# A change to a kernel

A Trainium2 kernel in Tile. Each change is traced through the code before it is run; then its result is given, and at the end why.

## The inputs

From the reference program:

~~~python
kernel_name = 'mk_flamingo_gated_d2_seqx_r4_b9f3e1'
~~~

The reference program's inputs, by name, type and shape:

~~~text
x: float32 [32, 112, 256]
ctx_512: float32 [32, 375, 128]
g_xattn: float32 [2]
g_ffn: float32 [2]
L0_xattn_Wq: float32 [256, 256]
L0_xattn_bq: float32 [256]
L0_xattn_Wk: float32 [128, 256]
L0_xattn_bk: float32 [256]
L0_xattn_Wv: float32 [128, 256]
L0_xattn_bv: float32 [256]
L0_xattn_Wo: float32 [256, 256]
L0_xattn_bo: float32 [256]
L0_ffn_wf: float32 [256, 256]
L0_ffn_uf: float32 [256, 256]
L0_ffn_bf: float32 [256]
L0_ffn_wi: float32 [256, 256]
L0_ffn_ui: float32 [256, 256]
L0_ffn_bi: float32 [256]
L0_ffn_wc: float32 [256, 256]
L0_ffn_uc: float32 [256, 256]
L0_ffn_bc: float32 [256]
L0_ffn_wo: float32 [256, 256]
L0_ffn_uo: float32 [256, 256]
L0_ffn_bo: float32 [256]
L0_ffn_in_c: float32 [256]
L1_xattn_Wq: float32 [256, 1024]
L1_xattn_Wk: float32 [128, 1024]
L1_xattn_Wv: float32 [128, 1024]
L1_xattn_Wo: float32 [1024, 256]
L1_xattn_bo: float32 [256]
L1_ffn_centroids: float32 [64, 256]
L1_ffn_expert_biases: float32 [64]
L1_ffn_Ws_up: float32 [256, 128]
L1_ffn_Ws_down: float32 [128, 256]
L1_ffn_W_up: float32 [64, 256, 128]
L1_ffn_W_down: float32 [64, 128, 256]
~~~

## The kernel

This version passes the check below. Parts that the changes do not touch are left out, as marked.

~~~python
from collections import deque
from contextlib import ExitStack
from functools import partial
from itertools import islice
import concourse.bass as bass
import concourse.tile as tile
from concourse import mybir
from concourse._compat import with_exitstack
from concourse.masks import make_identity
F32 = mybir.dt.float32
F32R = mybir.dt.float32r
BF = mybir.dt.bfloat16
I32 = mybir.dt.int32
AF = mybir.ActivationFunctionType
ALU = mybir.AluOpType
AX = mybir.AxisListType
ET = mybir.EngineType
PSUM = bass.MemoryType.PSUM
DRAM = bass.MemoryType.DRAM
B, S, D = 32, 112, 256
LKV, LKP, DC = 375, 376, 128
NH = 16
KC, NKC = 125, 3
G = 4
NG = B // G
GT = G * S
INNER = 1024
E, F, TOPK = 64, 128, 8
EPS = 1e-5
MAGIC = 0x5F3759DF
REPLACED = -3.0e38
XR, C_W, C_POS, C_TOK = 273, 256, 264, 272
NT = (B * S * TOPK - E) // 128 + E
NONE = float(1 << 20)
C_BQ, C_BK, C_BV, C_INC, C_BG = 0, 2, 4, 6, 8
R_BO0, R_BOF, R_BO1, R_EB, R_G = 0, 256, 512, 768, 832
NROW = 836
@with_exitstack
def flamingo_kernel(ctx: ExitStack, tc: tile.TileContext, a: dict, out: bass.AP):
    nc = tc.nc
    const = ctx.enter_context(tc.tile_pool(name="const", bufs=1))
    small = ctx.enter_context(tc.tile_pool(name="small", bufs=4))
    dram = ctx.enter_context(tc.tile_pool(name="dram", bufs=1, space=DRAM))
    ident = const.tile([128, 128], F32, tag="ident", name="ident")
    make_identity(nc, ident)
    cols = const.tile([128, 14], F32, tag="cols", name="cols")
    nc.sync.dma_start(cols, a["cols"])
    rows = const.tile([S, NROW], F32, tag="rows", name="rows")
    nc.scalar.dma_start(rows, a["rows"].partition_broadcast(S))
    tg = const.tile([S, 4], F32, tag="tg", name="tg")
    nc.scalar.activation(tg, rows[:, R_G : R_G + 4], AF.Tanh)
    xd = dram.tile([B, S, D], F32, tag="xd", name="xd")
    x2d = dram.tile([B, S, D], F32, tag="x2d", name="x2d")
    def inverse_std(var, n, tag):
        v = small.tile([S, n], F32, tag="rs_v", name=f"rs_v_{tag}")
        y = small.tile([S, n], F32, tag="rs_y", name=f"rs_y_{tag}")
        t = small.tile([S, n], F32, tag="rs_t", name=f"rs_t_{tag}")
# ... lines 58 to 63 left out
        for _ in range(3):
# ... lines 65 to 71 left out
    def at_once(steps):
        while True:
            try:
                next(steps)
            except StopIteration as e:
                return e.value
    def row_stats(x4, tag):
        mv = small.tile([S, G, 2], F32, tag="mv", name=f"mv_{tag}")
        for j in range(G):
            st = small.tile([S, 6], F32, tag="bn", name=f"bn_{tag}_{j}")
            nc.vector.bn_stats(st, x4[:, j, :])
            nc.vector.bn_aggr(mv[:, j, :], st)
            yield
        rstd = at_once(inverse_std(mv[:, :, 1], G, tag))
        yield
        return mv, rstd
    def split(hi, lo, src, scale=None):
        if scale is None:
            nc.scalar.copy(hi, src)
            nc.vector.tensor_tensor(lo, src, hi.bitcast(F32), ALU.subtract)
        else:
            nc.scalar.activation(hi, src, AF.Copy, scale=scale)
            nc.vector.scalar_tensor_tensor(lo, src, scale, hi.bitcast(F32), ALU.mult, ALU.subtract)
    class Fill:
        def __init__(self, *names):
            self.queues = {n: deque() for n in names}
            self.order = deque(names)
        def add(self, name, pieces):
            self.queues[name].append(pieces)
        def one(self, name):
            q = self.queues[name]
            while q:
                try:
                    next(q[0])
                    return True
                except StopIteration:
                    q.popleft()
            return False
        def step(self, n=1, name=None):
            for _ in range(n):
                if name:
                    self.one(name)
                    continue
                for _ in range(len(self.order)):
                    self.order.rotate(-1)
                    if self.one(self.order[-1]):
                        break
        def drain(self, name=None):
            names = [name] if name else self.order
            while any(self.queues[m] for m in names):
                for m in names:
                    self.one(m)
    def iota(t, pattern, up=0):
        nc.gpsimd.iota(t, pattern=pattern, base=0, channel_multiplier=up,
                       allow_small_or_imprecise_dtypes=True)
    cent = const.tile([128, 2, E], F32, tag="cent", name="cent")
    nc.scalar.dma_start(cent, a["centT"].rearrange("(c p) e -> p c e", p=128))
    line = const.tile([128, 128], F32, tag="line", name="line")
    iota(line, [[1, 128]])
    part = const.tile([128, 1], F32, tag="part", name="part")
    iota(part, [[0, 1]], 1)
    before = const.tile([S, S], BF, tag="before", name="before")
    nc.vector.tensor_scalar(before, line[:S, :S], part[:S], None, ALU.is_gt)
    ones = const.tile([128, 128], F32, tag="ones", name="ones")
    nc.vector.memset(ones, 1.0)
    onesb = const.tile([S, S], BF, tag="onesb", name="onesb")
    nc.vector.memset(onesb, 1.0)
    tok0 = const.tile([S, G], F32, tag="tok0", name="tok0")
    iota(tok0, [[S * TOPK, G]], TOPK)
    tri = const.tile([E, E], F32, tag="tri", name="tri")
    nc.vector.tensor_scalar(tri, line[:E, :E], part[:E], None, ALU.is_ge)
    xbuf = dram.tile([NT * 128, XR], F32, tag="xbuf", name="xbuf")
    ybuf = dram.tile([B * S * TOPK, D], F32, tag="ybuf", name="ybuf")
    xTd = dram.tile([NG, 128, 2, GT], F32, tag="xTd", name="xTd")
    ti = const.tile([E, NT], F32, tag="ti", name="ti")
    iota(ti, [[1, NT]])
    past = const.tile([E, NT], F32, tag="past", name="past")
    nc.vector.memset(past, 0.0)
    zero = const.tile([E, E], F32, tag="zero", name="zero")
    nc.vector.memset(zero, 0.0)
    routing = {"count": zero[:1], "blocks": zero[:1], "col": zero[:, :1], "off": zero[:1]}
    def scatter(group, *args, **kw):
        ins = nc.gpsimd.indirect_dma_start(*args, **kw).ins
        tc.declare_no_dep(ins, group=group, reason="each row is written once")
        tc.add_to_no_dep_group(group, ins)
    def route(g, x4, pool, psum):
        mv, rstd = yield from row_stats(x4, f"e{g}")
        row = pool.tile([S, G, XR], F32, tag="row", name=f"row_{g}", bufs=2)
        for j in range(G):
# ... lines 161 to 165 left out
        xT = pool.tile([128, 2, GT], F32, tag="xTe", name=f"xTe_{g}")
# ... lines 167 to 182 left out
        biased = pool.tile([S, G, E], F32, tag="biased", name=f"biased_{g}")
        rest = pool.tile([S, G, E], F32, tag="rest", name=f"rest_{g}")
        aff = pool.tile([S, G, E], F32, tag="aff", name=f"aff_{g}")
        mask = pool.tile([S, G, E], BF, tag="mask", name=f"mask_{g}")
# ... lines 187 to 191 left out
        for j in range(G):
            top = small.tile([S, TOPK], F32, tag="top", name=f"top_{g}_{j}")
# ... lines 194 to 199 left out
        count, blocks, col, off = (routing[n] for n in ("count", "blocks", "col", "off"))
        def line_tile(name, dtype=F32, shape=(1, E), bufs=1):
            return small.tile(list(shape), dtype, tag=name, name=f"{name}_{g}", bufs=bufs)
# ... lines 203 to 211 left out
        routing["blocks"] = line_tile("blocks", bufs=2)
        nc.vector.tensor_copy(routing["blocks"], up)
        yield
        nc.tensor.matmul(pc[:, 1, :1], routing["blocks"], ones[:1, :1], start=True, stop=True)
# ... lines 216 to 231 left out
        nc.vector.tensor_tensor(m3[:, 2], pc[:1, 3, :], routing["blocks"], ALU.subtract)
        nc.vector.scalar_tensor_tensor(m3[:, 2], m3[:, 2], 128.0, off, ALU.mult, ALU.subtract)
        has = line_tile("has")
        nc.vector.tensor_tensor(has, routing["blocks"], blocks, ALU.is_gt)
# ... lines 236 to 243 left out
        nc.tensor.matmul(pr, before, mask, start=False, stop=False, **kw)
# ... lines 245 to 250 left out
        rank = pool.tile([S, G, E], F32, tag="biased", name=f"rank_{g}")
# ... lines 252 to 255 left out
        slot = pool.tile([S, G, E], F32, tag="rest", name=f"slot_{g}")
# ... lines 257 to 267 left out
        w = pool.tile([S, G, TOPK], F32, tag="w", name=f"w_{g}")
        for j in range(G):
            for k in range(TOPK):
                junk = small.tile([S, E], F32, tag="junk", name=f"junk_{g}_{j}_{k}", bufs=2)
# ... lines 272 to 277 left out
        nc.scalar.activation(w, w, AF.Exp, scale=-1.0)
        nc.vector.tensor_scalar(w, w, 1.0, None, ALU.add)
        nc.vector.reciprocal(w, w)
        tot = small.tile([S, G], F32, tag="wtot", name=f"wtot_{g}")
        nc.vector.tensor_reduce(tot, w, AX.X, ALU.add)
        yield
        nc.vector.tensor_scalar(tot, tot, 1e-8, None, ALU.add)
        nc.vector.reciprocal(tot, tot)
        nc.vector.tensor_tensor(
            row[:, :, C_W : C_W + TOPK], w, tot.unsqueeze(2).to_broadcast([S, G, TOPK]), ALU.mult
        )
        pos = pool.tile([S, G, TOPK], I32, tag="pos", name=f"pos_{g}", bufs=2)
# ... lines 290 to 301 left out
    qkd = [dram.tile([4, 128, 2, G, DC], F32, tag=f"qkd{i}", name=f"qkd{i}") for i in range(2)]
    wvod = [dram.tile([128, NH, D], F32, tag=f"wvod{i}", name=f"wvod{i}") for i in range(2)]
    xTd0 = dram.tile([B, 128, 2, S], F32, tag="xTd0", name="xTd0")
    kd = [dram.tile([6, 2, 128, LKP], BF, tag=f"kd{i}", name=f"kd{i}") for i in range(2)]
    qd = [dram.tile([2, 6, 128, GT], BF, tag=f"qd{i}", name=f"qd{i}") for i in range(2)]
    RP = 96
    CH = (128, 128, LKV - 256)
    MANUAL = {ET.PE, ET.DVE, ET.Activation, ET.Pool}
    PM = 3
    STACK = 2
    def layer0(rp, ps_g):
        with ExitStack() as ph:
            wp = ph.enter_context(tc.tile_pool(name="w0", bufs=1))
            pool = ph.enter_context(tc.tile_pool(name="a0", bufs=2))
            ps_s = ph.enter_context(tc.tile_pool(name="ps_s0", bufs=2, space=PSUM))
            ps_t = ph.enter_context(tc.tile_pool(name="ps_t0", bufs=2, space=PSUM))
            ps_m = ph.enter_context(tc.tile_pool(name="ps_m0", bufs=2, space=PSUM))
            ps_u = ph.enter_context(tc.tile_pool(name="ps_u0", bufs=1, space=PSUM))
            order = ph.enter_context(ExitStack())
            order.enter_context(tc.manual_schedule(engines=MANUAL))
            def psum(shape, name, dtype=F32):
                return ps_m.tile(shape, dtype, tag="m", name=name)
            x4s = {}
            def load_x(g):
                x4s[g] = pool.tile([S, G, D], F32, tag="x4", name=f"x4_{g}", bufs=3)
                nc.sync.dma_start(x4s[g], a["x"][g * G : (g + 1) * G].rearrange("b s d -> s b d"))
            cTs = {}
            def load_context(b):
                raw = pool.tile([DC, LKP], F32, tag="raw", name=f"raw0_{b}", bufs=2)
                nc.sync.dma_start(raw, a["ctxT"][:, b, :])
                cT = [pool.tile([DC, LKP], F32R, tag=f"cT{i}", name=f"c0T{i}_{b}") for i in range(2)]
                nc.gpsimd.tensor_copy(cT[0], raw)
                nc.gpsimd.tensor_tensor(cT[1], raw, cT[0].bitcast(F32), ALU.subtract)
                cTs[b] = cT
            load_context(0)
            load_x(0)
            def weights(name, n, width, split_up, queue=nc.sync, pool=wp):
                raw = pool.tile([128, n, width], F32, tag=name, name=f"{name}_raw")
                queue.dma_start(raw, a[name].rearrange("(c p) m -> p c m", p=128))
                if not split_up:
                    return raw
                parts = [wp.tile([128, n, width], F32R, tag=f"{name}{i}", name=f"{name}_{i}") for i in range(2)]
                split(parts[0], parts[1], raw)
                return parts
# ... lines 346 to 354 left out
            hcols = rp.tile([128, 14], F32, tag="hcols", name="hcols")
            nc.vector.tensor_scalar(hcols, cols, 0.5, None, ALU.mult)
            qcols = wp.tile([128, 2], F32, tag="qcols", name="qcols")
            nc.vector.tensor_scalar(qcols, cols[:, C_BQ : C_BQ + 2], 0.25, None, ALU.mult)
            identb = wp.tile([S, S], BF, tag="identb", name="identb")
            nc.vector.tensor_copy(identb, ident[:S, :S])
            gbo = wp.tile([S, D], F32, tag="gbo0", name="gbo0")
            pb = psum([S, D], "pb")
            for c in range(2):
                bv = pool.tile([128, S], F32, tag="bv", name=f"bv{c}")
# ... lines 365 to 370 left out
            pad = wp.tile([128, XR], F32, tag="pad", name="pad")
            nc.vector.memset(pad, 0.0)
            nc.vector.memset(pad[:, C_TOK : C_TOK + 1], NONE)
            def clear(b):
                i0, i1 = b * NT // B, (b + 1) * NT // B
                tc.keep_in_program_order(
                    nc.sync.dma_start(
                        xbuf[i0 * 128 : i1 * 128].rearrange("(n p) r -> p n r", p=128),
                        pad.unsqueeze(1).to_broadcast([128, i1 - i0, XR]),
                    )
                )
            fill = Fill("keys", "recurrence", "queries", "fold")
            between = Fill("maxima", "parts", "rows", "steps")
            def betweens(n):
                for _ in range(n):
                    for name in between.order:
                        between.one(name)
            def normed(x, n, tag, xn):
                mv = small.tile([S, n, 2], F32, tag=f"mv{n}", name=f"mv_{tag}")
                st = small.tile([S, n, 6], F32, tag=f"bn{n}", name=f"bn_{tag}")
# ... lines 391 to 404 left out
            NK = 6
            kbufs = []
            for i in range(NK):
                t = wp.tile([RP + 3, 8, LKP], BF, tag=f"kstack{i}", name=f"kstack{i}")
# ... lines 409 to 411 left out
            def three(hi_mid_lo, src, bias, name, then=None):
# ... lines 413 to 415 left out
                def others():
                    rest = pool.tile([128, n], F32, tag=f"rest{n}", name=f"rest_{name}", bufs=1)
                    nc.vector.scalar_tensor_tensor(rest, src, bias, p[0], ALU.add, ALU.subtract)
                    yield
                    nc.vector.tensor_copy(p[1], rest)
                    yield
                    nc.vector.tensor_tensor(p[2], rest, p[1], ALU.subtract)
                    yield
                    if then:
                        then()
                between.add("parts", others())
            def stack_keys(b, half):
                t = kbufs[(2 * b + half) % NK]
                nc.sync.dma_start(
                    t[:RP].rearrange("p h n -> p (h n)"),
                    kd[b % 2][:, half].rearrange("s (d h) n -> s d (h n)", h=8),
                )
                kstacks[b, half] = t
            def stack_queries(b, half):
                t = pool.tile([RP + 3, 8, S], BF, tag="qstack", name=f"qstack_{b}_{half}", bufs=6)
                nc.sync.dma_start(
                    t[:RP],
                    qd[b // G % 2][half, :, :, b % G * S : (b % G + 1) * S].rearrange(
                        "s (d h) n -> (s d) h n", h=8
                    ),
                )
                qstacks[b, half] = t
            def keys_values(b):
                cT = cTs.pop(b)
                kp = pool.tile([128, 3, 2, LKP], BF, tag="kp", name=f"kp_{b}", bufs=1)
                def store():
                    for s0, n in ((0, 3), (3, 2), (5, 1)):
                        nc.sync.dma_start(
                            kd[b % 2][s0 : s0 + n].rearrange("s c p n -> p (s c) n"),
                            kp[:, :n].rearrange("p s c n -> p (s c) n"),
                        )
# ... lines 452 to 463 left out
                v_ = pool.tile([128, NKC, D], F32, tag="v", name=f"v_{b}", bufs=3)
# ... lines 465 to 477 left out
            def query_rows(g):
                xn = pool.tile([S, G, D], F32, tag="xn", name=f"xn0_{g}", bufs=1)
                x4 = x4s[g]
                yield from normed(lambda j: x4[:, j, :], G, f"q{g}", xn)
                xns[g] = xn
            def queries(g):
# ... lines 484 to 486 left out
                xT = pool.tile([128, 2, GT], F32, tag="xT", name=f"x0T_{g}", bufs=1)
# ... lines 488 to 496 left out
                qp = pool.tile([128, 2, 3, GT], BF, tag="qp", name=f"qp_{g}", bufs=1)
                def store(c):
                    for s0, n, i in ((0, 3, 0), (3, 2, 1), (5, 1, 2)):
                        nc.sync.dma_start(
                            qd[g % 2][c, s0 : s0 + n].rearrange("s p n -> p s n"),
                            qp[:, c, i].unsqueeze(1).to_broadcast([128, n, GT]),
                        )
# ... lines 504 to 515 left out
            state = wp.tile([128, 2, S], F32, tag="c0", name="c0")
# ... lines 517 to 523 left out
            def step_rows(t0):
                xn = pool.tile([S, 2, D], F32, tag="xnr", name=f"xnr_{t0}", bufs=2)
                x4 = x4s[t0 // G]
                yield from normed(lambda j: x4[:, (t0 + j) % G, :], 2, f"r{t0}", xn)
                rns[t0] = xn
            def recur(t0):
# ... lines 530 to 532 left out
                xT = rp.tile([128, 2, 2, S], F32, tag="xTr", name=f"xTr_{t0}", bufs=2)
# ... lines 534 to 543 left out
                def advance(gates, c, new):
                    nc.vector.scalar_tensor_tensor(
                        gates[:, 0, :], gates[:, 1, :], 1.0, gates[:, 0, :], ALU.add, ALU.mult
                    )
                    nc.vector.scalar_tensor_tensor(
                        gates[:, 2, :], gates[:, 2, :], 1.0, c, ALU.add, ALU.mult
                    )
                    nc.vector.scalar_tensor_tensor(
                        new, gates[:, 2, :], 0.5, gates[:, 0, :], ALU.mult, ALU.add
                    )
                pending = None
                for j in range(2):
                    t = t0 + j
                    c = rec["c"]
                    new = rp.tile([128, 2, S], F32, tag="c", name=f"c_{t}", bufs=2)
                    for m in range(2):
                        pg = ps_g.tile([128, 3, S], F32, tag="g", name=f"pg_{t}_{m}")
# ... lines 561 to 579 left out
                        gates = rp.tile([128, 3, S], F32, tag="gates", name=f"gates_{t}_{m}", bufs=2)
# ... lines 581 to 589 left out
            def fold():
                def load(name, hg, n):
                    t = pool.tile([128, 2, n], F32, tag=name, name=f"{name}_{hg}", bufs=1)
                    nc.sync.dma_start(
                        t, a[name].rearrange("(c p) m -> p c m", p=128)[:, 2 * hg : 2 * hg + 2]
                    )
                    return t
                for hg in range(4):
# ... lines 598 to 600 left out
                    for odd in range(2):
# ... lines 602 to 609 left out
                        f = [
                            pool.tile([128, 2, 2, DC], F32R, tag=f"fold{i}", name=f"fqk{i}_{hg}_{odd}", bufs=1)
# ... lines 612 to 622 left out
                        f = [
                            pool.tile([128, 2, D], F32R, tag=f"fold{i}", name=f"fvo{i}_{hg}_{odd}", bufs=1)
# ... lines 625 to 633 left out
            def scores(b, h):
                half = h // 8
                if h % 8 == 0:
                    nmaxs[b, half] = small.tile([S, 8], F32, tag="nmax", name=f"nmax0_{b}_{half}")
                ps = ps_s.tile([S, LKP], F32, tag="s", name=f"ps0_{b}_{h}")
                nc.tensor.matmul(
                    ps, qstacks[b, half][:RP, h % 8], kstacks[b, half][:RP, h % 8],
                    start=True, stop=True,
                )
                nc.vector.tensor_reduce(
                    nmaxs[b, half][:, h % 8 : h % 8 + 1], ps[:, :LKV], AX.X, ALU.max, negate=True
                )
            def maxima(b, half):
                nmax = nmaxs.pop((b, half))
                n3 = small.tile([S, 3, 8], BF, tag="n3", name=f"n3_{b}_{half}")
                rest = small.tile([S, 8], F32, tag="nrest", name=f"nrest_{b}_{half}")
                def parts():
                    nc.vector.tensor_copy(n3[:, 0], nmax)
                    yield
                    nc.vector.tensor_tensor(rest, nmax, n3[:, 0], ALU.subtract)
                    yield
                    nc.vector.tensor_copy(n3[:, 1], rest)
                    yield
                    nc.vector.tensor_tensor(n3[:, 2], rest, n3[:, 1], ALU.subtract)
                    yield
# ... lines 659 to 664 left out
                mT = pool.tile([24, S], BF, tag="mT", name=f"mT_{b}_{half}")
                nc.scalar.copy(mT, pm)
                nc.sync.dma_start(qstacks[b, half][RP:], mT)
            def exponentials(b, hq, kc):
# ... lines 669 to 671 left out
                pt = ps_t.tile([128, GT], F32, tag="t", name=f"pt0_{b}_{hq}_{kc}")
# ... lines 673 to 679 left out
                pT = pool.tile([128, GT], F32, tag="pT", name=f"pT_{b}_{hq}_{kc}", bufs=8)
                nc.scalar.activation(pT[:n], pt[:n], AF.Exp)
                pTs[b, hq, kc] = pT
                if kc == 1:
                    accs[b, hq] = pool.tile([128, GT], F32, tag="acc", name=f"acc_{b}_{hq}", bufs=5)
# ... lines 685 to 687 left out
            def attend(b, half, kc):
                if half == 0 and kc == 0:
                    pus[b] = ps_u.tile([128, 2, 2, S], F32, tag="u", name=f"pu0_{b}")
# ... lines 691 to 701 left out
            def finish(b):
                u = pool.tile([128, 4, S], F32, tag="usb", name=f"usb_{b}", bufs=1)
# ... lines 704 to 710 left out
                z = pool.tile([128, GT], F32, tag="z", name=f"z_{b}", bufs=1)
# ... lines 712 to 717 left out
                inv = small.tile([S, NH], F32, tag="inv", name=f"inv0_{b}")
# ... lines 719 to 727 left out
                o = pool.tile([S, 2, 4, 2, 16], F32, tag="o", name=f"o_{b}", bufs=1)
# ... lines 729 to 740 left out
                oT = pool.tile([128, 2, S], F32, tag="oT", name=f"oT_{b}", bufs=1)
# ... lines 742 to 752 left out
            def run(it):
                for _ in it:
                    between.drain("parts")
# ... lines 756 to 774 left out
            PLAN = ("queries", "keys", "queries", "keys", "keys", "keys")
# ... lines 776 to 836 left out
            def rest():
                fill.drain()
                run(last)
            return rest, rec
    def recurrence_output(g, pool, psum, w, x4):
        wot, cterm = w
        xT = pool.tile([128, G, 2, S], F32, tag="xn", name=f"xTo_{g}", bufs=1)
        nc.sync.dma_start(xT, xTd0[g * G : (g + 1) * G].rearrange("b p c s -> p b c s"))
        for j in range(G):
# ... lines 846 to 848 left out
            h = pool.tile([S, D], F32, tag="h0", name=f"h0_{g}_{j}", bufs=1)
# ... lines 850 to 855 left out
    def attention1(rest, rec, rec_pools):
        with ExitStack() as ph:
            wp = ph.enter_context(tc.tile_pool(name="wvo", bufs=1))
            wvo = [wp.tile([128, NH, D], F32R, tag=f"wvo{i}", name=f"wvo{i}") for i in range(2)]
            gbo = wp.tile([S, D], F32, tag="gbo", name="gbo")
            nc.vector.tensor_scalar(gbo, rows[:, R_BO1 : R_BO1 + D], tg[:, 1:2], None, ALU.mult)
            wot = wp.tile([128, 2, D], F32, tag="wot", name="wot")
            cterm = wp.tile([S, D], F32, tag="cterm", name="cterm")
            cpool = ph.enter_context(tc.tile_pool(name="c1", bufs=2))
            xgs, xTs, cts, qks, qs = {}, {}, {}, {}, {}
            def context(b):
                raw = cpool.tile([DC, LKP], F32, tag="rawT", name=f"rawT_{b}", bufs=1)
                nc.sync.dma_start(raw, a["ctxT"][:, b, :])
                rawn = cpool.tile([KC, NKC, DC], F32, tag="rawN", name=f"rawN_{b}", bufs=1)
                nc.sync.dma_start(rawn, a["ctx"][b].rearrange("(c p) d -> p c d", p=KC))
                cT = [cpool.tile([DC, LKP], F32R, tag=f"cT{i}", name=f"cT{i}_{b}", bufs=6) for i in range(2)]
                cN = [cpool.tile([KC, NKC, DC], F32R, tag=f"cN{i}", name=f"cN{i}_{b}", bufs=6) for i in range(2)]
                for t, r in ((cT, raw), (cN, rawn)):
                    nc.gpsimd.tensor_copy(t[0], r)
                    nc.gpsimd.tensor_tensor(t[1], r, t[0].bitcast(F32), ALU.subtract)
                cts[b] = (cT, cN)
            def load_x(g):
                xgs[g] = cpool.tile([S, G, D], F32, tag="xg", name=f"xg_{g}")
                nc.sync.dma_start(xgs[g], xd[g * G : (g + 1) * G].rearrange("b s d -> s b d"))
            def load_qk(k):
                qks[k] = [cpool.tile([128, 2, G, DC], F32R, tag=f"qk{i}", name=f"qk{i}_{k}") for i in range(2)]
                for i in range(2):
                    nc.sync.dma_start(qks[k][i].bitcast(F32), qkd[i][k % 4])
            context(0)
            load_x(0)
            uot = cpool.tile([128, 2, D], F32, tag="qk0", name="uot")
# ... lines 887 to 896 left out
            cfin = wp.tile([128, 2, S], F32, tag="cfin", name="cfin")
            nc.vector.tensor_copy(cfin, rec["c"])
            rec_pools.close()
            pool = ph.enter_context(tc.tile_pool(name="a1", bufs=2))
            rpool = ph.enter_context(tc.tile_pool(name="route", bufs=1))
            ps_s = ph.enter_context(tc.tile_pool(name="ps_s", bufs=3, space=PSUM))
            ps_t = ph.enter_context(tc.tile_pool(name="ps_t", bufs=2, space=PSUM))
            ps_m = ph.enter_context(tc.tile_pool(name="ps_m", bufs=1, space=PSUM))
            ps_o = ph.enter_context(tc.tile_pool(name="ps_o", bufs=1, space=PSUM))
            def psum_t(shape, name):
                return ps_t.tile(shape, F32, tag="t", name=name)
            fill = deque()
            def step(n=1):
                for _ in range(n):
                    while fill:
                        try:
                            next(fill[0])
                            break
                        except StopIteration:
                            fill.popleft()
            def prepare(g):
# ... lines 918 to 920 left out
                xn = pool.tile([S, G, D], F32, tag="xn", name=f"xn_{g}", bufs=1)
# ... lines 922 to 930 left out
                xT = [pool.tile([128, 2, GT], F32R, tag=f"xT{i}", name=f"xT{i}_{g}") for i in range(2)]
# ... lines 932 to 941 left out
            def queries(k, j):
                w, xT = qks[k], xTs[k // 4]
                pq = ps_m.tile([128, GT], F32, tag="m", name=f"pq_{k}_{j}")
# ... lines 945 to 951 left out
                q = [pool.tile([128, GT], F32R, tag=f"q{i}", name=f"q{i}_{k}_{j}", bufs=7) for i in range(2)]
# ... lines 953 to 955 left out
            class Item:
                def __init__(self, n):
                    self.n, self.k, self.b4 = n, n // 4, n % 4
                    self.g, self.hg = n // 16, n // 4 % 4
                    self.b = self.g * G + self.b4
                    self.p = pool.tile([S, G, LKP], F32, tag="p", name=f"p_{n}")
                    self.nmax = small.tile([S, 4], F32, tag="nmax", name=f"nmax_{n}")
                    self.tot = small.tile([S, 4], F32, tag="tot", name=f"tot_{n}")
                    self.inv = small.tile([S, 4], F32, tag="inv", name=f"inv_{n}")
                    self.pT = {}
                def scores(self, j):
                    cT, q = cts[self.b][0], qs[self.k, j]
                    ps = ps_s.tile([S, LKP], F32, tag="s", name=f"ps_{self.n}_{j}")
# ... lines 969 to 978 left out
                def normalise(self, j0):
                    js = slice(j0, j0 + 2)
                    nc.vector.reciprocal(self.inv[:, js], self.tot[:, js])
                    nc.vector.tensor_scalar(
                        self.p[:, j0, :LKV], self.p[:, j0, :LKV], self.inv[:, j0 : j0 + 1],
                        None, ALU.mult,
                    )
                    j1 = j0 + 1
                    nc.scalar.activation(
                        self.p[:, j1, :LKV], self.p[:, j1, :LKV], AF.Copy,
                        scale=self.inv[:, j1 : j1 + 1],
                    )
                def transpose(self, kc):
                    pt = psum_t([KC, GT], f"pt_{self.n}_{kc}")
                    for j in range(4):
                        nc.tensor.transpose(
                            pt[:, j * S : (j + 1) * S], self.p[:, j, kc * KC : (kc + 1) * KC],
                            ident[:S, :S],
                        )
                    pT = [pool.tile([KC, GT], F32R, tag=f"pT{i}", name=f"pT{i}_{self.n}_{kc}", bufs=4) for i in range(2)]
                    split(pT[0], pT[1], pt)
                    self.pT[kc] = pT
                def attend(self, kc):
                    if kc == 0:
                        self.pu = ps_m.tile([128, GT], F32, tag="m", name=f"pu_{self.n}")
                    cN, pT = cts[self.b][1], self.pT[kc]
                    for i, (u, v) in enumerate(((0, 0), (1, 0), (0, 1))):
                        nc.tensor.matmul(
                            self.pu, cN[u][:, kc, :], pT[v],
                            start=(kc == 0 and i == 0), stop=(kc == 2 and i == 2),
                        )
                    if kc == 2:
                        self.u = [pool.tile([128, GT], F32R, tag=f"u{i}", name=f"u{i}_{self.n}") for i in range(2)]
                        split(self.u[0], self.u[1], self.pu)
                def output(self):
                    if self.hg == 0 and self.b4 % 2 == 0:
                        po[self.b4 // 2] = ps_o.tile(
                            [S, 2, D], F32, tag=f"o{self.b4 // 2}", name=f"po_{self.n}"
                        )
                    o = po[self.b4 // 2][:, self.b4 % 2, :]
                    for i, (u, v) in enumerate(((0, 0), (0, 1), (1, 0))):
                        for j in range(4):
                            nc.tensor.matmul(
                                o, self.u[u][:, j * S : (j + 1) * S], wvo[v][:, 4 * self.hg + j, :],
                                start=(self.hg == 0 and self.b4 % 2 == 0 and i == 0 and j == 0),
                                stop=(self.hg == 3 and self.b4 % 2 == 1 and i == 2 and j == 3),
                                skip_group_check=True,
                            )
                    if self.hg == 3:
                        xb = xgs[self.g][:, self.b4, :]
                        nc.vector.scalar_tensor_tensor(xb, o, tg[:, 1:2], xb, ALU.mult, ALU.add)
                        if self.b4 == 3:
                            nc.sync.dma_start(
                                x2d[self.g * G : (self.g + 1) * G].rearrange("b s d -> s b d"),
                                xgs[self.g],
                            )
                            fill.append(route(self.g, xgs[self.g], rpool, psum_t))
# ... lines 1036 to 1048 left out
            N = 16 * NG
# ... lines 1050 to 1086 left out
            items[N - 1].output()
            while fill:
                step()
    def experts():
        with ExitStack() as ph:
            wp = ph.enter_context(tc.tile_pool(name="we", bufs=1))
            resident = ExitStack()
            w = resident.enter_context(tc.tile_pool(name="wres", bufs=1)).tile(
                [128, E, 512], F32, tag="w", name="w"
            )
# ... lines 1097 to 1099 left out
            sh = wp.tile([S, B, D], F32, tag="sh", name="sh")
            su = wp.tile([128, 2, F], F32, tag="su", name="su")
            nc.sync.dma_start(su, a["ws_up"].rearrange("(c p) f -> p c f", p=128))
            sdn = wp.tile([F, D], F32, tag="sdn", name="sdn")
            nc.sync.dma_start(sdn, a["ws_down"])
            k8 = wp.tile([128, TOPK], F32, tag="k8", name="k8")
            iota(k8, [[1, TOPK]])
            slot1 = wp.tile([128, NT], F32, tag="slot1", name="slot1")
            iota(slot1, [[128, NT]], 1)
            nc.vector.tensor_scalar(slot1, slot1, 1.0, None, ALU.add)
            wcol = wp.tile([1, NT], I32, tag="wcol", name="wcol")
            ps_t = ph.enter_context(tc.tile_pool(name="ps_te", bufs=2, space=PSUM))
            ps_u = ph.enter_context(tc.tile_pool(name="ps_u", bufs=3, space=PSUM))
            ps_y = ph.enter_context(tc.tile_pool(name="ps_y", bufs=3, space=PSUM))
            def shared(g, pool):
                xT = pool.tile([128, 2, GT], F32, tag="xTs", name=f"xTs_{g}")
                nc.sync.dma_start(xT, xTd[g])
                pu = ps_u.tile([F, GT], F32, tag="u", name=f"pus_{g}")
                for k in range(2):
                    nc.tensor.matmul(pu, su[:, k, :], xT[:, k, :], start=(k == 0), stop=(k == 1))
                h = pool.tile([F, GT], F32, tag="hs", name=f"hs_{g}")
                nc.scalar.activation(h, pu, AF.Silu)
                for j in range(G):
                    py = ps_y.tile([S, D], F32, tag="y", name=f"pys_{g}_{j}")
                    nc.tensor.matmul(py, h[:, j * S : (j + 1) * S], sdn, start=True, stop=True)
                    nc.vector.tensor_copy(sh[:, g * G + j, :], py)
            with tc.tile_pool(name="sh", bufs=2) as pool:
                for g in range(NG):
                    shared(g, pool)
            pe = ps_t.tile([1, NT], F32, tag="t", name="pe")
# ... lines 1130 to 1133 left out
            def column(i, engine):
                return nc.values_load(
                    wcol[:1, i : i + 1], engines=(engine,), min_val=0, max_val=(E - 1) * 512,
                    skip_runtime_bounds_check_because="6 bits times 512",
                )
            tiles = {}
            def load(i, pool):
                n = min(2, NT - i)
                xr = pool.tile([128, 2, XR], F32, tag="xr", name=f"xr_{i}", bufs=4)
                nc.sync.dma_start(
                    xr[:, :n], xbuf[i * 128 : (i + n) * 128].rearrange("(n p) r -> p n r", p=128)
                )
                for j in range(n):
                    tiles[i + j] = {"x": xr[:, j]}
            def transpose(i, pool):
                t = tiles[i]
                t["wu"] = pool.tile([128, 2, F], F32, tag="wu", name=f"wu_{i}")
                nc.scalar.copy(
                    t["wu"].rearrange("p c f -> p (c f)"),
                    wflat[:, bass.ds(column(i, ET.Activation), 2 * F)],
                )
                pt = ps_t.tile([128, 2, 128], F32, tag="t", name=f"pte_{i}")
                for c in range(2):
                    nc.tensor.transpose(pt[:, c, :], t["x"][:, c * 128 : (c + 1) * 128], ident)
                t["xT"] = pool.tile([128, 2, 128], F32, tag="xT", name=f"xT_{i}")
                nc.vector.tensor_copy(t["xT"], pt)
            def up(i, pool):
                t = tiles[i]
                xr = t["x"]
                pu = ps_u.tile([F, 128], F32, tag="u", name=f"pu_{i}")
                for c in range(2):
                    nc.tensor.matmul(
                        pu, t["wu"][:, c, :], t["xT"][:, c, :], start=(c == 0), stop=(c == 1)
                    )
                t["h"] = pool.tile([F, 128], F32, tag="h", name=f"h_{i}")
                nc.scalar.activation(t["h"], pu, AF.Silu)
                t["wd"] = pool.tile([128, 2], F32, tag="wd", name=f"wd_{i}", bufs=4)
                junk = pool.tile([128, 2, TOPK], F32, tag="junk", name=f"junk_{i}")
                for m, src in enumerate((xr[:, C_W : C_W + TOPK], k8)):
                    nc.vector.scalar_tensor_tensor(
                        junk[:, m], xr[:, C_POS : C_POS + TOPK], slot1[:, i : i + 1], src,
                        ALU.is_equal, ALU.mult, accum_out=t["wd"][:, m : m + 1],
                    )
                t["to"] = pool.tile([128, 1], I32, tag="to", name=f"to_{i}", bufs=8)
                nc.vector.tensor_scalar(
                    t["to"], t["wd"][:, 1:2], xr[:, C_TOK : C_TOK + 1], None, ALU.add
                )
            def down(i, pool):
                t = tiles.pop(i)
                py = ps_y.tile([128, D], F32, tag="y", name=f"py_{i}")
                nc.tensor.matmul(
                    py, t["h"], wflat[:, bass.ds(column(i, ET.PE) + 2 * F, D)], start=True, stop=True
                )
                y = pool.tile([128, D], F32, tag="y", name=f"y_{i}", bufs=8)
                if i % 3:
                    nc.scalar.activation(y, py, AF.Copy, scale=t["wd"][:, 0:1])
                else:
                    nc.vector.tensor_scalar(y, py, t["wd"][:, 0:1], None, ALU.mult)
                scatter(
                    "y", ybuf, bass.IndirectOffsetOnAxis(ap=t["to"], axis=0), y, None,
                    bounds_check=B * S * TOPK - 1, oob_is_err=False,
                )
            with tc.tile_pool(name="e", bufs=3) as pool:
                for i in range(0, 6, 2):
                    load(i, pool)
                transpose(0, pool)
                transpose(1, pool)
                up(0, pool)
                for i in range(NT):
                    if i % 2 == 0 and i + 6 < NT:
                        load(i + 6, pool)
                    if i + 2 < NT:
                        transpose(i + 2, pool)
                    if i + 1 < NT:
                        up(i + 1, pool)
                    down(i, pool)
            resident.close()
            with tc.tile_pool(name="ec", bufs=4) as pool:
                for b in range(B):
                    if b % G == 0:
                        g = b // G
                        x4 = pool.tile([S, G, D], F32, tag="x4", name=f"x4c_{g}", bufs=2)
                        nc.sync.dma_start(
                            x4, x2d[g * G : (g + 1) * G].rearrange("b s d -> s b d")
                        )
                    yb = pool.tile([S, TOPK, D], F32, tag="yb", name=f"yb_{b}")
                    (nc.sync if b % 2 else nc.scalar).dma_start(
                        yb,
                        ybuf[b * S * TOPK : (b + 1) * S * TOPK].rearrange("(s k) d -> s k d", k=TOPK),
                    )
                    yr = pool.tile([S, D], F32, tag="yr", name=f"yr_{b}", bufs=2)
                    nc.vector.tensor_reduce(yr, yb.rearrange("s k d -> s d k"), AX.X, ALU.add)
                    nc.vector.tensor_tensor(yr, yr, sh[:, b, :], ALU.add)
                    xb = x4[:, b % G, :]
                    nc.vector.scalar_tensor_tensor(xb, yr, tg[:, 3:4], xb, ALU.mult, ALU.add)
                    if b % G == G - 1:
                        nc.gpsimd.dma_start(
                            out[g * G : (g + 1) * G].rearrange("b s d -> s b d"), x4
                        )
    rec_pools = ExitStack()
    rp = rec_pools.enter_context(tc.tile_pool(name="rec", bufs=1, side="right"))
    ps_g = rec_pools.enter_context(tc.tile_pool(name="ps_g", bufs=1, space=PSUM, side="right"))
# ... lines 1236 to 1238 left out
def kernel(**inputs):
# ... lines 1240 to 1243 left out
    def col(*names):
        return [i[n].reshape(2, 128).T for n in names]
# ... lines 1246 to 1280 left out
    aps = {
        k[3:]: nc.dram_tensor(k, v.shape, mybir.dt.from_np(v.dtype), kind="ExternalInput").ap()
        for k, v in arrays.items()
    }
    out = nc.dram_tensor("out", (B, S, D), F32, kind="ExternalOutput").ap()
# ... lines 1286 to 1289 left out
~~~

## The check

Each version is built for the chip and then run in the instruction-level simulator with its race detector on. The run must end, and the outputs must be finite and agree with the reference within bounds. A version can fail by a data race, a semaphore race, a deadlock, NaN or inf, wrong values, a read of memory that it has not written, or a refusal by the build. The simulator fills memory that was never written with NaN and refuses most reads of bytes that still belong to an earlier tile. Tile gives a tile its slot at its first write; tiles of one tag take their slots in the order in which the code first writes them, while other ready work may be reordered; a deadlock over slots is found when the kernel is built. The race detector takes semaphore waits and drains, with what follows from them, as order. Queue order serves between TensorE's matmuls and transposes, except in the row-tile case below; on another engine it does not order a compute instruction's write after an earlier compute instruction's read, whatever the distance. It also counts as data races, when nothing orders them, two engines on one PSUM bank and 32-partition quadrant, reads included; two matmuls from different row tiles of one tiling mode into one bank and quadrant; and two Pool instructions in which different Q7 cores both read or both write the same 16 partitions, the cores being counted from each operand's start partition. A wait on an engine's compute instruction covers its earlier compute instructions. Most reads of SBUF or PSUM bytes last written under another tensor's name are refused, padding included.

## Change 1, to the kernel above

~~~diff
--- before.py
+++ after.py
@@ -153,6 +153,8 @@
     def scatter(group, *args, **kw):
         ins = nc.gpsimd.indirect_dma_start(*args, **kw).ins
         tc.declare_no_dep(ins, group=group, reason="each row is written once")
+        if group == "y":
+            tc.declare_no_dep(ins, group="sums", reason="rows of tokens whose tiles are done")
         tc.add_to_no_dep_group(group, ins)
     def route(g, x4, pool, psum):
         mv, rstd = yield from row_stats(x4, f"e{g}")
@@ -283,8 +285,9 @@
         yield
         nc.vector.tensor_scalar(tot, tot, 1e-8, None, ALU.add)
         nc.vector.reciprocal(tot, tot)
-        nc.vector.tensor_tensor(
-            row[:, :, C_W : C_W + TOPK], w, tot.unsqueeze(2).to_broadcast([S, G, TOPK]), ALU.mult
+        nc.vector.scalar_tensor_tensor(
+            row[:, :, C_W : C_W + TOPK], w, tg[:, 3:4],
+            tot.unsqueeze(2).to_broadcast([S, G, TOPK]), ALU.mult, ALU.mult,
         )
         pos = pool.tile([S, G, TOPK], I32, tag="pos", name=f"pos_{g}", bufs=2)
         nc.vector.tensor_scalar(pos, row[:, :, C_POS : C_POS + TOPK], -1.0, None, ALU.add)
@@ -1087,21 +1090,15 @@
             items[N - 1].output()
             while fill:
                 step()
+    DONE = 2
     def experts():
         with ExitStack() as ph:
             wp = ph.enter_context(tc.tile_pool(name="we", bufs=1))
-            resident = ExitStack()
-            w = resident.enter_context(tc.tile_pool(name="wres", bufs=1)).tile(
-                [128, E, 512], F32, tag="w", name="w"
-            )
+            w = wp.tile([128, E, 512], F32, tag="w", name="w")
             for i in range(4):
                 nc.scalar.dma_start(w[:, i * 16 : (i + 1) * 16], a["w"][:, i * 16 : (i + 1) * 16])
             wflat = w.rearrange("p e f -> p (e f)")
             sh = wp.tile([S, B, D], F32, tag="sh", name="sh")
-            su = wp.tile([128, 2, F], F32, tag="su", name="su")
-            nc.sync.dma_start(su, a["ws_up"].rearrange("(c p) f -> p c f", p=128))
-            sdn = wp.tile([F, D], F32, tag="sdn", name="sdn")
-            nc.sync.dma_start(sdn, a["ws_down"])
             k8 = wp.tile([128, TOPK], F32, tag="k8", name="k8")
             iota(k8, [[1, TOPK]])
             slot1 = wp.tile([128, NT], F32, tag="slot1", name="slot1")
@@ -1124,6 +1121,10 @@
                     nc.tensor.matmul(py, h[:, j * S : (j + 1) * S], sdn, start=True, stop=True)
                     nc.vector.tensor_copy(sh[:, g * G + j, :], py)
             with tc.tile_pool(name="sh", bufs=2) as pool:
+                su = pool.tile([128, 2, F], F32, tag="su", name="su", bufs=1)
+                nc.sync.dma_start(su, a["ws_up"].rearrange("(c p) f -> p c f", p=128))
+                sdn = pool.tile([F, D], F32, tag="sdn", name="sdn", bufs=1)
+                nc.sync.dma_start(sdn, a["ws_down"])
                 for g in range(NG):
                     shared(g, pool)
             pe = ps_t.tile([1, NT], F32, tag="t", name="pe")
@@ -1138,13 +1139,31 @@
                 )
             tiles = {}
             def load(i, pool):
-                n = min(2, NT - i)
-                xr = pool.tile([128, 2, XR], F32, tag="xr", name=f"xr_{i}", bufs=4)
+                n = min(4, NT - i)
+                xr = pool.tile([128, 4, XR], F32, tag="xr", name=f"xr_{i}", bufs=2)
                 nc.sync.dma_start(
                     xr[:, :n], xbuf[i * 128 : (i + n) * 128].rearrange("(n p) r -> p n r", p=128)
                 )
+                both = pool.tile([128, 2, 4, TOPK], F32, tag="both", name=f"both_{i}", bufs=2)
+                wd = pool.tile([128, 2, 4], F32, tag="wd", name=f"wd_{i}")
+                to = pool.tile([128, 4], I32, tag="to", name=f"to_{i}", bufs=4)
+                nc.vector.tensor_tensor(
+                    both[:, 0, :n], xr[:, :n, C_POS : C_POS + TOPK],
+                    slot1[:, i : i + n].unsqueeze(2).to_broadcast([128, n, TOPK]), ALU.is_equal,
+                )
+                nc.vector.tensor_tensor(
+                    both[:, 1, :n], both[:, 0, :n],
+                    k8.unsqueeze(1).to_broadcast([128, n, TOPK]), ALU.mult,
+                )
+                nc.vector.tensor_tensor(
+                    both[:, 0, :n], both[:, 0, :n], xr[:, :n, C_W : C_W + TOPK], ALU.mult
+                )
+                nc.vector.tensor_reduce(wd[:, :, :n], both[:, :, :n], AX.X, ALU.add)
+                nc.vector.tensor_tensor(to[:, :n], wd[:, 1, :n], xr[:, :n, C_TOK], ALU.add)
                 for j in range(n):
-                    tiles[i + j] = {"x": xr[:, j]}
+                    tiles[i + j] = {
+                        "x": xr[:, j], "w": wd[:, 0, j : j + 1], "to": to[:, j : j + 1]
+                    }
             def transpose(i, pool):
                 t = tiles[i]
                 t["wu"] = pool.tile([128, 2, F], F32, tag="wu", name=f"wu_{i}")
@@ -1159,7 +1178,6 @@
                 nc.vector.tensor_copy(t["xT"], pt)
             def up(i, pool):
                 t = tiles[i]
-                xr = t["x"]
                 pu = ps_u.tile([F, 128], F32, tag="u", name=f"pu_{i}")
                 for c in range(2):
                     nc.tensor.matmul(
@@ -1167,69 +1185,72 @@
                     )
                 t["h"] = pool.tile([F, 128], F32, tag="h", name=f"h_{i}")
                 nc.scalar.activation(t["h"], pu, AF.Silu)
-                t["wd"] = pool.tile([128, 2], F32, tag="wd", name=f"wd_{i}", bufs=4)
-                junk = pool.tile([128, 2, TOPK], F32, tag="junk", name=f"junk_{i}")
-                for m, src in enumerate((xr[:, C_W : C_W + TOPK], k8)):
-                    nc.vector.scalar_tensor_tensor(
-                        junk[:, m], xr[:, C_POS : C_POS + TOPK], slot1[:, i : i + 1], src,
-                        ALU.is_equal, ALU.mult, accum_out=t["wd"][:, m : m + 1],
-                    )
-                t["to"] = pool.tile([128, 1], I32, tag="to", name=f"to_{i}", bufs=8)
-                nc.vector.tensor_scalar(
-                    t["to"], t["wd"][:, 1:2], xr[:, C_TOK : C_TOK + 1], None, ALU.add
-                )
             def down(i, pool):
                 t = tiles.pop(i)
                 py = ps_y.tile([128, D], F32, tag="y", name=f"py_{i}")
                 nc.tensor.matmul(
                     py, t["h"], wflat[:, bass.ds(column(i, ET.PE) + 2 * F, D)], start=True, stop=True
                 )
-                y = pool.tile([128, D], F32, tag="y", name=f"y_{i}", bufs=8)
+                y = pool.tile([128, D], F32, tag="y", name=f"y_{i}", bufs=5)
                 if i % 3:
-                    nc.scalar.activation(y, py, AF.Copy, scale=t["wd"][:, 0:1])
+                    nc.scalar.activation(y, py, AF.Copy, scale=t["w"])
                 else:
-                    nc.vector.tensor_scalar(y, py, t["wd"][:, 0:1], None, ALU.mult)
+                    nc.vector.tensor_scalar(y, py, t["w"], None, ALU.mult)
                 scatter(
                     "y", ybuf, bass.IndirectOffsetOnAxis(ap=t["to"], axis=0), y, None,
                     bounds_check=B * S * TOPK - 1, oob_is_err=False,
                 )
+            def residual(g, pool):
+                x4 = pool.tile([S, G, D], F32, tag="four", name=f"x4c_{g}", bufs=2)
+                nc.sync.dma_start(x4, x2d[g * G : (g + 1) * G].rearrange("b s d -> s b d"))
+                yield
+                for j in range(G):
+                    s_ = sh[:, g * G + j, :]
+                    nc.vector.scalar_tensor_tensor(
+                        s_, s_, tg[:, 3:4], x4[:, j, :], ALU.mult, ALU.add
+                    )
+                    yield
+            def sums(b, pool):
+                rows_ = ybuf[b * S * TOPK : (b + 1) * S * TOPK].rearrange("(s k) d -> s k d", k=TOPK)
+                for k in range(0, TOPK, 4):
+                    y4 = pool.tile([S, 4, D], F32, tag="four", name=f"y4_{b}_{k}", bufs=2)
+                    ins = nc.sync.dma_start(y4, rows_[:, k : k + 4])
+                    tc.add_to_no_dep_group("sums", ins.ins)
+                    yield
+                    nc.vector.tensor_tensor(y4[:, :2], y4[:, :2], y4[:, 2:], ALU.add)
+                    yield
+                    nc.vector.tensor_tensor(y4[:, 0], y4[:, 0], y4[:, 1], ALU.add)
+                    nc.vector.tensor_tensor(sh[:, b, :], sh[:, b, :], y4[:, 0], ALU.add)
+                    yield
+                if b % G == G - 1:
+                    yield
+                    nc.sync.dma_start(
+                        out[b - G + 1 : b + 1].rearrange("b s d -> s b d"),
+                        sh[:, b - G + 1 : b + 1, :],
+                    )
             with tc.tile_pool(name="e", bufs=3) as pool:
-                for i in range(0, 6, 2):
+                fill = Fill("residual", "sums")
+                for g in range(NG):
+                    fill.add("residual", residual(g, pool))
+                for i in range(0, 8, 4):
                     load(i, pool)
                 transpose(0, pool)
                 transpose(1, pool)
                 up(0, pool)
                 for i in range(NT):
-                    if i % 2 == 0 and i + 6 < NT:
-                        load(i + 6, pool)
+                    if i % 4 == 0 and i + 8 < NT:
+                        load(i + 8, pool)
                     if i + 2 < NT:
                         transpose(i + 2, pool)
                     if i + 1 < NT:
                         up(i + 1, pool)
                     down(i, pool)
-            resident.close()
-            with tc.tile_pool(name="ec", bufs=4) as pool:
-                for b in range(B):
-                    if b % G == 0:
-                        g = b // G
-                        x4 = pool.tile([S, G, D], F32, tag="x4", name=f"x4c_{g}", bufs=2)
-                        nc.sync.dma_start(
-                            x4, x2d[g * G : (g + 1) * G].rearrange("b s d -> s b d")
-                        )
-                    yb = pool.tile([S, TOPK, D], F32, tag="yb", name=f"yb_{b}")
-                    (nc.sync if b % 2 else nc.scalar).dma_start(
-                        yb,
-                        ybuf[b * S * TOPK : (b + 1) * S * TOPK].rearrange("(s k) d -> s k d", k=TOPK),
-                    )
-                    yr = pool.tile([S, D], F32, tag="yr", name=f"yr_{b}", bufs=2)
-                    nc.vector.tensor_reduce(yr, yb.rearrange("s k d -> s d k"), AX.X, ALU.add)
-                    nc.vector.tensor_tensor(yr, yr, sh[:, b, :], ALU.add)
-                    xb = x4[:, b % G, :]
-                    nc.vector.scalar_tensor_tensor(xb, yr, tg[:, 3:4], xb, ALU.mult, ALU.add)
-                    if b % G == G - 1:
-                        nc.gpsimd.dma_start(
-                            out[g * G : (g + 1) * G].rearrange("b s d -> s b d"), x4
-                        )
+                    g, late = divmod(i - DONE - (E - 1), GT * TOPK // 128)
+                    if late == 0 and 0 < g <= NG:
+                        for b in range(g * G - G, g * G):
+                            fill.add("sums", sums(b, pool))
+                    fill.step()
+                fill.drain()
     rec_pools = ExitStack()
     rp = rec_pools.enter_context(tc.tile_pool(name="rec", bufs=1, side="right"))
     ps_g = rec_pools.enter_context(tc.tile_pool(name="ps_g", bufs=1, space=PSUM, side="right"))
~~~

### Trace

1. The diff in order.
- `scatter`: "y" scatters also declare no dependency on group "sums".
- `route`: the weights in `row` gain the factor `tg[:, 3:4]`.
- `experts`: `w` moves into `wp`; `su` and `sdn` move into pool "sh" with bufs=1.
- `load`: four tiles at a time, `xr` bufs=2, with new `both`, `wd` and `to` computed there.
- `up`: the weight and token arithmetic is removed.
- `down`: uses `t["w"]`, and `y` has bufs=5.
- New generators `residual` and `sums` share tag "four", bufs=2.
- The main loop loads at `i + 8` and feeds `fill`; the final block that read `ybuf` and wrote `out` is removed.

2. Weights. `w` is [S, G, 8], `tg[:, 3:4]` is [S, 1], and `tot` is broadcast to [S, G, 8]. All are SBUF fp32 operands starting at partition 0. `tg` is written at the start of the kernel. The routed part thus carries the gate in its weight, while the shared part gets it in `residual` through `s_, s_, tg[:, 3:4], x4[:, j, :], ALU.mult, ALU.add`. The gate is applied once to each part, so the algebra is preserved.

3. `load`. `slot1[:, i : i + n]` is [128, n], broadcast over 8, and compared with `xr[:, :n, C_POS : C_POS + TOPK]`. `both[:, 1]` is formed from `both[:, 0]` before `both[:, 0]` is multiplied by the weights in place, so neither product is spoiled. The reduction gives [128, 2, n], and `to` adds C_TOK. For padding rows C_TOK was filled with NONE = 1048576, which is above 28671, so the scatter drops them as before. For the last load, i = 284, n = min(4, 287 - 284) = 3, and only `:n` parts are written and read. Every entry of `tiles` points at written columns.

4. Can the `xr` slots deadlock? Loads 0 and 4 take both slots. At i = 0, `load(8, pool)` stands before `transpose(2)` and `transpose(3)`, which still read `xr_0`. The third `xr` therefore must wait for work later in the code. That work needs `wu`, `xT` (three slots each) and two `ps_t` slots; `up(0)` and the copies of earlier transposes release those, and nothing there reads `xr_8`. Ready work may pass the blocked load, so no cycle appears. At i = 4, `load(12)` waits in the same way for transposes 6 and 7. `wd_12` needs `wd_0`, last read by `down(3)`, already issued. `to` has four slots. The question closes without a cycle.

5. Tag "four". A residual takes five yields: one load and four rows. Eight groups need about 40 pieces, one per trip, and `fill.step()` starts at i = 0, so residuals end near i = 40. The first sums are added at i = 93, as step 7 derives. The two users do not overlap, and all residual writes of `sh` precede the sums on `sh`. Within `sums` a slot is held for three pieces and then freed. Per group there are 4 × 6 + 1 = 25 yields in 28 trips, which keeps pace.

6. Do early reads of `ybuf` miss rows? The scatter declares itself free of group "sums"; the reads are only added to that group by `tc.add_to_no_dep_group("sums", ins.ins)`. The call naming the exempted instruction is made for scatters, so a read still depends on scatters earlier in the code. Later scatters need not wait for reads, and this rests on disjoint rows. For g groups the tile count is at most (3584g - 64)//128 + 64 = 28g + 63, the formula of `NT`, given that blocks accumulate group by group as `routing["blocks"]` suggests; some of those lines are left out. Sums for g groups are added when `down(28g + 65)` has been written, beyond the last needed tile 28g + 62. Later scatters touch other tokens' rows.

7. Trips of the feed. `g, late = divmod(i - DONE - (E - 1), GT * TOPK // 128)` is divmod(i - 65, 28), as 448 × 8 / 128 = 28. From i = 65 on, zero remainders fall at i = 65 (g = 0, excluded), 93 (g = 1, b 0..3), 121, 149, 177, 205, 233, 261 (g = 7, b 24..27), then 289 (g = 8, b 28..31).
How far does the loop run? NT = (28672 - 64)//128 + 64 = 223 + 64 = 287, so `for i in range(NT)` ends at i = 286. There i - 65 = 221 = 7 × 28 + 25, giving g = 7 and late = 25. The trip with g = 8 never comes.

8. Does anything after the loop add the last group? The only line is `fill.drain()`, which consumes queued generators. `fill.add("sums", ...)` occurs only under `if late == 0 and 0 < g <= NG`. The removed block, which wrote `out` for every b, has no other replacement: the sole printed write of `out` is in `sums`, under `b % G == G - 1`. With b reaching 27, the rows written are `out[0:28]`. `out[28:32]` is never written on any schedule. `out` is an ExternalOutput tensor, and memory never written holds NaN in the simulator.

9. Remaining space. The "e" pool is xr 8768, both 512, wd 96, to 128, wu 3072, xT 3072, h 1536, y 5120, four 8192: 30496 bytes. With `w` 131072 and `sh` 32768 the sum is 194336, plus roughly 2.3 KB in `wp` and 9 KB in `const`. The Trainium skill's SBUF page gives about 208 KiB usable, 212992 bytes. Tags of `small` are partly left out, so the exact total cannot be formed; relative to the passing version the growth is about 3 KB.

10. Weighing. The missing last group is certain on every schedule and is met when outputs are checked. Space is a possible earlier refusal, and a conservative race judgement on the exempted scatters is a lesser one. The forecast is NaN in the last four batches of the output.

Verdict before the run: it produces NaN or inf (chance of passing: 4 in 100).

### Result

The version produced NaN or inf.

~~~text
output 0 (32, 112, 256): relative error nan (under 2e-2 is asked for); farthest at (28, 0, 0): nan for -0.6899213790893555; 114688 of 917504 elements are not finite
~~~

## Trying a fix

Steps 7 and 8 found this fault. The 114688 non-finite elements are 4 × 112 × 256, starting at (28, 0, 0): exactly `out[28:32]`. The last group's `sums` must be queued after the loop, before `fill.drain()`, once all 287 `down` calls stand in the code.

~~~diff
--- before.py
+++ after.py
@@ -1251,4 +1251,6 @@
                             fill.add("sums", sums(b, pool))
                     fill.step()
+                for b in range(B - G, B):
+                    fill.add("sums", sums(b, pool))
                 fill.drain()
     rec_pools = ExitStack()
~~~

The loop feeds batches 0 to 27 and the patch feeds 28 to 31, so each batch is summed once and `out` is stored in eight pieces. The added reads follow every scatter in the code and no scatter comes after them. No tile tag or space is added. The remaining risk is a wrong value in the first 28 batches, which the NaN could have hidden; the run raised no race, so it weighs little. Chance of passing: 92 in 100.

The patched version passed the check.

The run confirms that batches 28 to 31 are now written and that no wrong value hid in the first 28; the patched version was not run on a chip. The patch cures the fault and keeps the change. It gives up no overlap, since change 1 never queued the last group's sums inside the tile loop.

## Why change 1 failed

The check decides by its rule on the outputs: they must be finite, and the simulator fills never-written memory with NaN. Before the change, `for b in range(B)` after the tile loop protected these rows, since it visited every batch whatever `NT` was. A chip would be harmed too, by the code alone: no instruction writes those four batches, so they keep whatever memory held (not run).

The trace in hindsight. Steps 7 and 8 decided it, and both hold. Step 6's block counts rest partly on left-out lines of `route`, and its reading of `declare_no_dep` and `add_to_no_dep_group` is a guess about the builder. The passing run raised no race and gave values within bounds, but it does not prove that reading for every routing of tokens. The builds and runs settle the slot doubt of step 4 and the space doubt of step 9: both versions ran to an output comparison, and the patched version keeps the same tile tags and pools.

To carry over. When a trailing loop over all groups is replaced by work queued from another loop at trip numbers offset by a delay, compute the trigger trip of the last group against the loop's last index, and check whether a final drain adds work or only finishes what is queued.
